# A change to a kernel

A Trainium2 kernel in raw Bass. Each change is traced through the code before it is run; then its result is given, and at the end why.

## The inputs

The reference program's inputs, by name, type and shape:

~~~text
x: float32 [1250, 1024]
src: int32 [40000]
dst: int32 [40000]
L0_gnn_W1: float32 [1024, 1500]
L0_gnn_b1: float32 [1500]
L0_gnn_W2: float32 [1500, 1024]
L0_gnn_b2: float32 [1024]
L0_ffn_W: float32 [1024, 1024]
L0_ffn_Wp: float32 [256, 1024]
L0_ffn_bp: float32 [256]
L0_ffn_sim: float32 [256, 4]
L0_ffn_temp: float32 [1]
L0_ffn_Wd0: float32 [1, 1024]
L0_ffn_Wu0: float32 [1024, 1]
L0_ffn_Wd1: float32 [2, 1024]
L0_ffn_Wu1: float32 [1024, 2]
L0_ffn_Wd2: float32 [4, 1024]
L0_ffn_Wu2: float32 [1024, 4]
L0_ffn_Wd3: float32 [8, 1024]
L0_ffn_Wu3: float32 [1024, 8]
~~~

## The kernel

This version passes the check below. Parts that the changes do not touch are left out, as marked.

~~~python
from contextlib import ExitStack
from math import ceil, floor, sqrt
import numpy as np
import concourse.bass as bass
from concourse import mybir
ALU = mybir.AluOpType
ACT = mybir.ActivationFunctionType
F32 = mybir.dt.float32
F16 = mybir.dt.float16
I32 = mybir.dt.int32
AX_X = mybir.AxisListType.X
P = 128
N = 1250
D = 1024
MID = 1500
E = 40000
PROJ = 256
RANKS = (1, 2, 4, 8)
NEXP = len(RANKS)
R = sum(RANKS)
PD = PROJ + R
CLAMP_MAX = float(np.log(1.0 / 0.01))
NT = -(-N // P)
FT = D // P
MT = -(-MID // P)
W = 16
NWIN = NT * P // W
SUP = 2 * W
NSUP = NT * P // SUP
SPT = P // SUP
KEYS = NT * W
NCH = -(-E // P)
CG = -(-NCH // P)
CROWS = CG * P
DSPLIT = [(0, 417), (417, 417), (834, 416)]
MIDP = MT * P
HALF = MIDP // 2
GP = 96
X_SCALE = 1024.0
ONE_PAIR = float(np.ones(2, np.float16).view(np.float32)[0])
T1_SCALE = 8.0
KG = 7
KRING = 4 * KG
SRING = 7 * KG
SLOTS = MT + 1
NG = -(-NCH // KG)
SPAN = 13
SKEYS = SPAN * NT
OVER = (SPAN - 1) * NT
OWN = SUP * NT
WBANK, WBANKS = 4, 4
WSLOTS = [1] * NWIN
WFIRST = list(range(NWIN + 1))
NSLOT = NWIN
def rows(t, n):
    return min(P, n - t * P)
REACH, REACH_0 = 4.8 / sqrt(E), 0.1 * P / E
BELOW, ABOVE, ROUND = 1.5, 0.5, 0.25
def chunk_ends():
    low, high = [], []
    for c in range(NCH):
        u = min((c + 1) * P / E, 1.0)
        a = REACH * sqrt(max(u - u * u, 1e-6)) + REACH_0
        low.append(max(0, ceil(N * max(u - a, 0.0) ** 2 - BELOW - ROUND)))
        high.append(min(N - 1, floor(N * (u + a) ** 2 + ABOVE + ROUND)))
    return low, high
LOW, HIGH = chunk_ends()
assert all((1 + sum(LOW[c] <= d <= HIGH[c] for c in range(NCH))) * P + 1 <= 2048 for d in range(N))
FIRST_CHUNK = [max(c for c in range(NCH) if LOW[c] < SUP * (u + 1)) for u in range(NSUP)]
LAST_CHUNK = [min(c for c in range(NCH) if HIGH[c] >= SUP * u) for u in range(NSUP)]
MARKS = sorted({c for c in range(NCH) if c % KG == 0 or c in LAST_CHUNK}, reverse=True)
def marks_to(c):
    return sum(1 for e in MARKS if e >= c)
def step_of(c):
    return NG - 1 - c // KG
def ended(u):
    return step_of(LAST_CHUNK[u])
FSLOT = 16
FBUFS = 3
NF = -(-NCH // FSLOT)
AHEAD = 2
def by_step(pairs):
    out = {NG: []}
    for step, item in pairs:
        out.setdefault(min(step, NG), []).append(item)
    return out
def by_vector(u):
    return u % 3 == 0 if u >= NSUP // 2 else u % 2 == 0
def taken_before(u, vector):
    return sum(1 for v in range(u, NSUP) if by_vector(v) == vector)
TAKE_V_AT = by_step((ended(u) + KRING // KG, u) for u in range(NSUP - 1, -1, -1) if by_vector(u))
TAKE_A_AT = by_step((ended(u) + 1, u) for u in range(NSUP - 1, -1, -1) if not by_vector(u))
JOIN_AT = by_step((ended(u) + 2, u) for u in range(NSUP - 2, -1, -1))
TAIL = 1
STATS_AT = by_step((3 + 2 * i, NT - 1 - i) for i in range(NT))
POOL_LO = 4
BATCHES = ((6, 10), (3, 6), (1, 3))
DEG_AT = by_step((ended(SPT * g) + 5, g) for g in range(NT - 1, 0, -1))
FACTOR_AT = {ended(SPT * b[0]) + 5: b for b in BATCHES}
VAL_AT = by_step((ended(SPT * b0) + 6 + b1 - 1 - g, g) for b0, b1 in BATCHES for g in range(b1 - 1, b0 - 1, -1))
HI_AT = by_step((ended(SPT * b0) + 8 + b1 - 1 - g, g) for b0, b1 in BATCHES for g in range(b1 - 1, b0 - 1, -1))
LO_AT = by_step((ended(SPT * b0) + 9 + 2 * (b1 - 1 - g), g) for b0, b1 in BATCHES
                for g in range(b1 - 1, max(b0, POOL_LO) - 1, -1))
SQ_A = 4
SIM_LATER = 5
SQ1_AT = {0: range(SQ_A, SQ_A + 4), 1: range(SQ_A + 4, SQ_A + 8), 2: range(SQ_A + 8, 2 * FT)}
W1_AT = {f: range(*v) for f, v in {3: (0, 3), 4: (3, 8), 5: (8, 12), 6: (12, 16)}.items()}
W2_AT = {7: (0, 1, 2), 8: (3, 4, 5), 9: (6, 7, 8), 10: (9, 10), 11: (11,)}
def build(nc, x, src_rows, dst_rows, ranges, line, member, W1, b1, W2, b2, WT, WpdT, bp, simT, temp, WuT, out):
    with ExitStack() as ctx:
        def sb(name, shape, dt):
            return ctx.enter_context(nc.sbuf_tensor(name, shape, dt))
        def sem(name):
            return ctx.enter_context(nc.semaphore(name))
        adj = sb("adj", [P, NT, NT * P], F16)
        arena2 = sb("arena2", [P, 2 * NT * D + NT * NT * P], F16)
        arena3 = sb("arena3", [P, SLOTS * 2048], F16)
        arena4 = sb("arena4", [P, 2 * NT * D], F16)
        class Carve:
            def __init__(self, arena, size):
                self.arena, self.at, self.size = arena, 0, size
            def take(self, n, dt=F16):
                words = n * (2 if dt != F16 else 1)
                v = self.arena[:, self.at:self.at + words]
                self.at += words
                assert self.at <= self.size, (self.at, self.size)
                return v if dt == F16 else v.bitcast(dt)
        A2, A3, A4 = 2 * NT * D + NT * NT * P, SLOTS * 2048, 2 * NT * D
        adj_flat = adj[:, :, :].rearrange("p t d -> p (t d)")
        pr = adj_flat[:, 0:2 * NT * PROJ].bitcast(F32).rearrange("p (t n) -> p t n", t=NT)
        extra = [adj_flat[:, 2 * NT * PROJ + 2 * D * i:2 * NT * PROJ + 2 * D * (i + 1)].bitcast(F32) for i in range(3)]
        c = Carve(arena2, A2)
        xs_hi = c.take(NT * D).rearrange("p (t f) -> p t f", t=NT)
        xs_lo = c.take(NT * D).rearrange("p (t f) -> p t f", t=NT)
        adj_rest = c.take(NT * NT * P).rearrange("p (t d) -> p t d", t=NT)
        c = Carve(arena2, A2)
        c.take(2 * NT * D)
        feat_words = c.take(FBUFS * FSLOT * P)
# ... lines 139 to 151 left out
        yT_lo = c.take(FT * NT * P).rearrange("p (k d) -> p k d", k=FT)
        wpd_lo = c.take(FT * PD + 8)[:, 0:FT * PD].rearrange("p (k n) -> p k n", k=FT)
        at = c.at
        rest2 = c.take(NT * NT * P).rearrange("p (t d) -> p t d", t=NT)
        c.at = at
        w_hi = c.take(FT * D).rearrange("p (k n) -> p k n", k=FT)
        c = Carve(arena4, A4)
        src_hot = c.take(SRING * P).rearrange("p (s n) -> p s n", s=SRING)
        at = c.at
        key_hot = c.take(KRING * SKEYS).rearrange("p (g s n) -> p g s n", s=KG, n=SKEYS)
        carry = c.take(NSUP * OVER).rearrange("p (u n) -> p u n", u=NSUP)
        feat = c.take(3 * CROWS).rearrange("p (j k e) -> p j k e", j=CG, k=3)
        keys = c.take(2 * CROWS).rearrange("p (h j e) -> p h j e", h=2, j=CG)
        slot_key = c.take(NG * KG * 2).rearrange("p (s two) -> p s two", two=2)
        key_iota = c.take(KEYS)
        place_row = c.take(NG * KG, I32)
        key_col = c.take(CROWS, F32)
        src_col = c.take(CROWS, F32)
        c = Carve(arena4, A4)
        c.take(at)
        dst_i, src_i, max_i, diff_i, up_i, low_i, sq_i = (c.take(CROWS, I32).rearrange("p (j e) -> p j e", j=CG)
                                                          for _ in range(7))
        key_slow = arena4[:, at:at + KEYS]
        c = Carve(arena4, A4)
        t1T = [c.take(FT * N).rearrange("p (k d) -> p k d", k=FT) for _ in range(2)]
        c = Carve(arena4, A4)
        z = [c.take(NT * D).rearrange("p (t f) -> p t f", t=NT) for _ in range(2)]
        c = Carve(arena4, A4)
        w_lo = c.take(FT * D).rearrange("p (k n) -> p k n", k=FT)
        g_rows = c.take(NT * GP).rearrange("p (t r) -> p t r", t=NT)
        gT = c.take(NT * P).rearrange("p (t d) -> p t d", t=NT)
# ... lines 183 to 188 left out
        stage = sb("stage", [P, 2, D], F32)
        junk = sb("junk", [P, D], mybir.dt.bfloat16)
        val = sb("val", [P, 2, 512], F32)
        row_bc = sb("row_bc", [P, 1280], F32)
        sim_bc = row_bc[:, 0:D].rearrange("p (e n) -> p e n", e=NEXP)
        bp_bc = row_bc[:, D:D + PROJ]
        ident = sb("ident", [P, P], F32)
        big16 = sb("big16", [P, 2 * P + 2], F16)
        ident16 = big16[:, P:2 * P]
        next_row, corner = big16[:, P + 1:2 * P + 1], big16[:, 1:P + 1]
        minus16 = sb("minus16", [P, P], F16)
        ones = sb("ones", [P, P], F32)
        ones16 = sb("ones16", [P, 2], F16)
        line16 = sb("line16", [P, P], F16)
        win_key = sb("win_key", [P, NWIN], F32)
        flag_i = sb("flag_i", [1, 2], I32)
        ends16 = sb("ends16", [P, 2 * CG], F16)
        place16 = sb("place16", [P, CG + 1], F16)
        ends_i = sb("ends_i", [P, 4 * CG], I32)
        cols = sb("cols", [P, 256], F32)
        used_cols = [0]
        def col(n):
            used_cols[0] += n
            assert used_cols[0] <= 256
            return cols[:, used_cols[0] - n:used_cols[0]]
# ... lines 214 to 224 left out
        b1c, b1s = col(MT), col(MT)
        small = sb("small", [P, 320], F32)
        used_small = [0]
        def sm(n):
            used_small[0] += n
            assert used_small[0] <= 320
            return small[:, used_small[0] - n:used_small[0]]
        w1_ss, w2_ss, w_ss, wpd_ss = sm(2 * FT), sm(MT), sm(FT), sm(FT)
        t1_ss, h_ss = sm(3 * FT), sm(3 * MT)
# ... lines 234 to 239 left out
        Z_, G_ = B1_, T1_
        C_H, C_P, C_B, C_L = range(4)
        gate = sb("gate", [P, 13, NT, NEXP], F32)
# ... lines 243 to 246 left out
        psum = ctx.enter_context(nc.psum_tensor("psum", [P, 8 * 512], F32))
        bank = [psum[:, i * 512:(i + 1) * 512] for i in range(8)]
        score = [psum[:, i * 512:(i + 2) * 512] for i in (0, 2)]
        rest_dram = nc.dram_tensor("adj_rest_dram", (P, NT * NT * P), F16, kind="Internal").ap()
        S = {}
        class Sems:
            def __getitem__(self, name):
                if name not in S:
                    S[name] = sem(name)
                return S[name]
        S_ = Sems()
# ... lines 258 to 263 left out
            def __init__(self, eng, s):
                self.eng, self.s, self.n = eng, S_[s], 0
            def __call__(self, ins):
                self.n += 1
                ins.then_inc(self.s, 1)
                self.eng.wait_ge(self.s, self.n)
# ... lines 270 to 284 left out
        at_buffer, before = [], []
# ... lines 286 to 292 left out
        def loaded(eng, i):
            b, number = at_buffer[i]
            eng.wait_ge(stage_in[b], 16 * number)
            return buffers[b]
        def stage_freed(eng, i):
            if loads[i][0] == "sq":
                eng.wait_ge(S_["stage_sq"], squares[i + 1])
            else:
                eng.wait_ge(S_["stage_lo"], i + 1 - squares[i + 1])
        def places(a, k, c0):
            if a == "W1":
                v = arena3[:, :].rearrange("p (s h k n) -> p s h k n", s=SLOTS, h=2, k=FT)
                q = slice(1 + c0 // P, 1 + (c0 + HALF) // P)
                return v[:, q, 0, k, :], v[:, q, 1, k, :], W1_
            if a == "W2":
                return w2_slot[k][:, 0, :], w2_slot[k][:, 1, :], W2_
            if a == "Wpd":
                return wpd_hi[:, k, :], wpd_lo[:, k, :], PD_
            return w_hi[:, k, :], w_lo[:, k, :], WW_
        def invert_root(eng, link, square, out, tmp, power=None, root=None):
            if root is None:
                link(eng.tensor_tensor(out, square, power, ALU.pow))
            else:
                link(eng.reciprocal(out, root))
            link(eng.tensor_tensor(tmp, out, out, ALU.mult))
            link(eng.tensor_tensor(tmp, tmp, square, ALU.mult))
            link(eng.tensor_scalar(tmp, tmp, -0.5, 1.5, ALU.mult, ALU.add))
            link(eng.tensor_tensor(out, out, tmp, ALU.mult))
        def scales(eng, link, c):
            link(eng.tensor_tensor(xscale[:, c], isd[:, c], rstd[:, c], ALU.mult))
            link(eng.tensor_scalar(xscale[:, c], xscale[:, c], X_SCALE, None, ALU.mult))
            return eng.tensor_tensor(xbias[:, c], xscale[:, c], nmean[:, c], ALU.mult)
        def wbank(u):
            return bank[WBANK + u % WBANKS]
        def own_part(b):
            return b[:, OVER:OVER + OWN].rearrange("p (d t) -> p t d", t=NT)
        def adj_window(u):
            return adj[:, :, bass.ds(u * SUP, SUP)]
        def rest_window(u):
            return adj_rest[:, :, bass.ds(u * SUP, SUP)]
        def slow_window(b):
            return b[:, 0:OWN].rearrange("p (d t) -> p t d", t=NT)
        NCONST = 7
        block = ctx.enter_context(nc.Block())
        @block.sync
        def _(sp):
            sp.dma_start(dst_i[:], dst_rows.rearrange("(j p) e -> p j e", p=P)).then_inc(S_["dst_in"], 16)
            sp.dma_start(src_i[:], src_rows.rearrange("(j p) e -> p j e", p=P)).then_inc(S_["src_in"], 16)
            sp.dma_start(line16[:], line).then_inc(S_["line_in"], 16)
            def load_x(t):
                m = rows(t, N)
                sp.dma_start(x_raw[0:m, t, :], x[t * P:t * P + m, :]).then_inc(x_in[t], 16)
            def load_features(q):
                r = (NF - 1 - q) * FSLOT
                for k in (2, 0, 1):
                    sp.dma_start(feat_rows[k:k + 1, q % FBUFS, :], feat[r % P:r % P + FSLOT, r // P, k, :])\
                        .then_inc(feat_in[q % FBUFS], 16)
            def load(i):
                kind, a, k, c0, n = loads[i]
                b = at_buffer[i][0]
                if before[i] is not None:
                    stage_freed(sp, before[i])
                elif b >= 2:
                    sp.wait_ge(S_["o_mm"], NT)
                m = rows(k, nrows[a])
                sp.dma_start(buffers[b][0:m, 0:n], dram[a][k * P:k * P + m, c0:c0 + n])\
                    .then_inc(stage_in[b], 16)
            load_x(NT - 1)
            load_x(NT - 2)
            sp.wait_ge(S_["feat_ones"], 1)
            sp.wait_ge(S_["feat_made_a"], 2)
            sp.wait_ge(S_["feat_made_v"], 1)
            for q in range(FBUFS):
                load_features(q)
            for t in range(NT - 3, -1, -1):
                load_x(t)
            for i in range(2):
                load(i)
            sp.wait_ge(S_["flag_set"], 1)
            bad = sp.value_load(flag_i[0:1, 0:1], min_val=0, max_val=P)
            with sp.If(bad == 0):
                for q in range(FBUFS, NF):
                    sp.wait_ge(S_["score_made"], step_of(FSLOT * (NF - 1 - (q - FBUFS))) + 1)
                    load_features(q)
            with sp.Else():
                sp.wait_ge(S_["flag_set"], 1)
            second_x = [i for i, l in enumerate(loads) if l[:2] == ("split", "Wpd")][2]
            for i in range(2, len(loads)):
                if i == second_x:
                    sp.wait_ge(S_["z_mm"], NT)
                    for t in range(NT):
                        m = rows(t, N)
                        sp.dma_start(x2[0:m, t, :], x[t * P:t * P + m, :]).then_inc(xr_in[t], 16)
                load(i)
        @block.gpsimd
        def _(gp):
# ... lines 389 to 395 left out
            for o, v in ((ones16[:], 1.0), (ones[:], 1.0), (place16[:], 0.0)):
                gp.memset(o, v).then_inc(S_["consts"], 1)
            gp.wait_ge(S_["cleared"], 1)
            rlink = Link(gp, "link_r")
            rlink(gp.iota(number, [[P, CG]], base=1, channel_multiplier=1, allow_small_or_imprecise_dtypes=True))
# ... lines 401 to 403 left out
            rlink(gp.tensor_scalar(reach, reach, 1e-6, None, ALU.max))
            gp.wait_ge(S_["cleared"], 5)
            rlink(gp.tensor_tensor(low_end, reach, minus_half[:, 0, 0:CG], ALU.pow))
            rlink(gp.tensor_tensor(reach, reach, low_end, ALU.mult))
# ... lines 408 to 419 left out
            for o, pattern in ((win_key[:], [[KEYS, NWIN]]),):
                gp.iota(o, pattern, base=0, channel_multiplier=0,
                        allow_small_or_imprecise_dtypes=True).then_inc(S_["consts"], 1)
            gp.wait_ge(S_["cleared"], 7)
            gp.dma_start(b1c, b1).then_inc(S_["b1_in"], 16)
            def source_lo(g):
                m = rows(g, N)
                gp.wait_ge(S_["xhi_made"], NT - g)
                gp.tensor_tensor(xs_lo[0:m, g, :], x_raw[0:m, g, :], xs_hi[0:m, g, :], ALU.subtract)\
                    .then_inc(S_["xlo_made"], 1)
            def x_val(g):
                m = rows(g, N)
                gp.tensor_scalar(x_raw[0:m, g, :], x_raw[0:m, g, :], xscale[0:m, g:g + 1], xbias[0:m, g:g + 1],
                                 ALU.mult, ALU.add).then_inc(S_["xval_made"], 1)
            def factors(glink, g0, g1):
                n, c = g1 - g0, slice(g0, g1)
                gp.wait_ge(S_["bn_made"], NT - (g0 if g0 >= 3 else 0))
                gp.wait_ge(S_["degree_out"], NT - g0)
                glink(gp.tensor_scalar(degv[:, c], degv[:, c], 1.0, None, ALU.max))
                invert_root(gp, glink, xsq[:, :, c], xinv[:, :, c], ntmp[:, :, 0:n], minus_half[:, :, 0:n])
                glink(scales(gp, glink, c))
                if g0 == TAIL:
                    t = slice(0, TAIL)
                    invert_root(gp, glink, xsq[:, 0, t], xinv[:, 0, t], ntmp[:, 0, t], minus_half[:, 0, t])
            def join(u):
                gp.wait_ge(S_["adj_v"], taken_before(u, True))
                gp.wait_ge(S_["adj_a"], taken_before(u, False))
                a = adj[:, :, u * SUP + SUP - SPAN + 1:u * SUP + SUP]
                gp.tensor_tensor(a, a, carry[:, u + 1, :].rearrange("p (d t) -> p t d", t=NT), ALU.add)\
                    .then_inc(S_["joined"], 1)
# ... lines 450 to 506 left out
            for j in range(2):
                c = slice(j * 512, (j + 1) * 512)
                gp.wait_ge(S_["res_made"], NT + j)
                gp.dma_start(out[t * P:t * P + m, c], res[t % 2][0:m, c]).then_inc(out_done[t % 2], 16)
            gp.wait_ge(out_done[(t + 1) % 2], 16 * (NT // 2))
            gp.wait_ge(out_done[t % 2], 16 * (NT // 2 + 1))
        @block.vector
        def _(dve):
            V = nc.vector
            link = Link(dve, "link_v")
            V.memset(cols[:], 0.0).then_inc(S_["cleared"], 1)
            dve.wait_ge(S_["cleared"], 1)
            V.memset(pair_one, ONE_PAIR).then_inc(S_["cleared"], 1)
            for o, v in ((eps_c, 1e-5), (minus_half, -0.5), (xsq, 1.0)):
                V.memset(o, v).then_inc(S_["cleared"], 1)
            for o in (small[:], gate[:]):
                V.memset(o, 0.0).then_inc(S_["cleared"], 1)
            dve.wait_ge(S_["dst_in"], 16)
            link(V.scalar_tensor_tensor(max_i, dst_i, float(NWIN * W), dst_i, ALU.is_lt, ALU.mult))
            V.tensor_reduce(cmax, max_i, AX_X, ALU.max)
            link(V.tensor_reduce(cmin, dst_i, AX_X, ALU.min))
            V.tensor_copy(ends16[:], ends).then_inc(S_["ends_made"], 1)
            dve.wait_ge(S_["src_in"], 16)
            V.tensor_scalar(low_i, src_i, P - 1, None, ALU.bitwise_and).then_inc(S_["sources_cut"], 1)
            dve.wait_ge(S_["sources_cut"], 1)
            V.tensor_tensor(sq_i, low_i, low_i, ALU.mult).then_inc(S_["sources_cut"], 1)
            V.tensor_scalar(over13, cmax, float(SPAN - 1), None, ALU.subtract)
            V.tensor_copy(ends_i[:, 0:CG], cmax)
            V.tensor_scalar(up_i, src_i, P.bit_length() - 1, None, ALU.logical_shift_right)
            dve.wait_ge(S_["sources_cut"], 2)
            dve.wait_ge(S_["feat_made_a"], 1)
# ... lines 538 to 560 left out
            def x_val(g):
                m = rows(g, N)
                V.tensor_scalar(x_raw[0:m, g, :], x_raw[0:m, g, :], xscale[0:m, g:g + 1], xbias[0:m, g:g + 1],
                                ALU.mult, ALU.add).then_inc(S_["xval_made_v"], 1)
            def source_lo(g):
                m = rows(g, N)
                dve.wait_ge(S_["xhi_made"], NT - g)
                V.tensor_tensor(xs_lo[0:m, g, :], x_raw[0:m, g, :], xs_hi[0:m, g, :], ALU.subtract)\
                    .then_inc(S_["xlo_made_v"], 1)
            def x_stats(t, link):
                m = rows(t, N)
                dve.wait_ge(x_in[t], 16)
                for j in range(2):
                    ins = V.bn_stats(stats[0:m, 6 * j:6 * j + 6], x_raw[0:m, t, j * 512:(j + 1) * 512])
                link(ins)
                link(V.bn_aggr(mv[0:m, :], stats[0:m, :].rearrange("p (a b) -> p a b", a=2)))
                V.tensor_scalar(nmean[0:m, t:t + 1], mv[0:m, 0:1], -1.0, None, ALU.mult)
                V.tensor_scalar(xsq[0:m, 0, t:t + 1], mv[0:m, 1:2], 1e-5, None, ALU.add).then_inc(S_["bn_made"], 1)
            def isd_diagonals(q):
                j = 2 - q
                if q < 2:
                    dve.wait_ge(S_["xval_made"], NT - SPT * j)
                else:
                    dve.wait_ge(S_["bcast_made"], 1)
                for i in range(4 * j, min(4 * j + 4, NT)):
                    ins = V.tensor_scalar(val[:, q % 2, (i % 4) * P:(i % 4 + 1) * P], ident[:], isd[:, i:i + 1],
                                          None, ALU.mult)
                ins.then_inc(S_["diag_made"], 1)
            def short_path():
# ... lines 590 to 598 left out
                def take(u):
                    dve.wait_ge(S_["mains_done"], marks_to(LAST_CHUNK[u]))
                    ins = V.tensor_copy(adj_window(u), own_part(wbank(u)))
                    if u:
                        ins = V.tensor_copy(carry[:, u, :], wbank(u)[:, 0:OVER])
                    ins.then_inc(S_["adj_v"], 1)
                for st in range(NG):
# ... lines 606 to 608 left out
                    if st >= KRING // KG:
                        dve.wait_ge(S_["mains_done"], marks_to(KG * (NG - 1 - (st - KRING // KG))))
                    for u in TAKE_V_AT.get(st, ()):
                        take(u)
# ... lines 613 to 626 left out
            def long_path():
# ... lines 628 to 638 left out
                with dve.Fori(0, NWIN) as w:
                    with dve.Fori(0, NCH) as c:
                        dve.wait_ge(S_["slow_used"], w * NCH + c + 1)
                        V.tensor_scalar(src_hot[:, 0, :], key_iota[:, 0:P], src_col[:, bass.ds(c, 1)], None,
                                        ALU.is_equal)
# ... lines 644 to 688 left out
            def split_lo(i):
                kind, a, k, c0, n = loads[i]
                m = rows(k, nrows[a])
                dve.wait_ge(S_["stage_hi"], i + 1 - squares[i + 1])
                hi, lo, p = places(a, k, c0)
                src = buffers[at_buffer[i][0]][0:m, 0:n]
                if a == "W1":
                    src = src.rearrange("p (s n) -> p s n", n=P)
                V.scalar_tensor_tensor(lo[0:m], src, pw[0:m, p:p + 1], hi[0:m], ALU.mult, ALU.subtract)\
                    .then_inc(S_["stage_lo"], 1)
            def norms_ready(n):
                dve.wait_ge(S_["norm_done"], n)
            def t1_val(i):
                f, (n0, n) = i // 3, DSPLIT[i % 3]
                if i % 3 == 0:
                    dve.wait_ge(S_["t1_mm"], f + 1)
                if i == 0:
                    dve.wait_ge(S_["bcast_used"], 3)
                if i >= 2:
                    dve.wait_ge(S_["t1_lo"], i - 1)
                V.tensor_tensor(val[:, i % 2, 0:n], bank[3 * (f % 2) + i % 3][:, 0:n], row_bc[:, n0:n0 + n], ALU.mult)\
                    .then_inc(S_["t1_val"], 1)
            def t1_lo(i):
                f, (n0, n) = i // 3, DSPLIT[i % 3]
                dve.wait_ge(S_["t1_hi"], i + 1)
                V.tensor_tensor(t1T[1][:, f, n0:n0 + n], val[:, i % 2, 0:n], t1T[0][:, f, n0:n0 + n], ALU.subtract)\
                    .then_inc(S_["t1_lo"], 1)
# ... lines 716 to 801 left out
            def yT_lo_tile(t):
                m = rows(t, N)
                for j in range(2):
                    dve.wait_ge(S_["yt_hi"], 2 * t + j + 1)
                    V.tensor_tensor(yT_lo[:, 4 * j:4 * j + 4, t * P:t * P + m],
                                    bank[6 + j][:, :].rearrange("p (k d) -> p k d", k=4)[:, :, 0:m],
                                    yT_hi[:, 4 * j:4 * j + 4, t * P:t * P + m], ALU.subtract)\
                        .then_inc(S_["yt_lo"], 1)
# ... lines 810 to 826 left out
            def sim_products(t):
                m = rows(t, N)
                dve.wait_ge(S_["p_val"], t + 1)
                for e in range(NEXP):
                    if t:
                        dve.wait_ge(S_["dots_made"], NEXP * (t - 1) + e + 1)
                    V.tensor_tensor_reduce(out=scratch[0:m, e, :], in0=pr[0:m, t, :], in1=sim_bc[0:m, e, :],
                                           scale=1.0, scalar=0.0, op0=ALU.mult, op1=ALU.add,
                                           accum_out=dots[0:m, t, e:e + 1]).then_inc(S_["dots_made"], 1)
# ... lines 836 to 860 left out
            def each(v):
                return v.unsqueeze(2).to_broadcast([P, NT, NEXP])
# ... lines 863 to 923 left out
        def _(act):
            A = nc.scalar.activation
            link = Link(act, "link_a")
            last_note = [None]
            def note_free():
                if last_note[0]:
                    act.wait_ge(S_[last_note[0][0]], last_note[0][1])
            def noted(name, value):
                last_note[0] = (name, value)
            def square(i):
                kind, a, k, c0, n = loads[i]
                m = rows(k, nrows[a])
                ss = {"W1": w1_ss, "W2": w2_ss, "W": w_ss, "Wpd": wpd_ss}[a]
                q = 2 * k + c0 // HALF if a == "W1" else k
                src = loaded(act, i)
                note_free()
                A(junk[0:m, 0:n], src[0:m, 0:n], ACT.Square, accum_out=ss[0:m, q:q + 1])\
                    .then_inc(S_["stage_sq"], 1)
                noted("stage_sq", squares[i + 1])
            def add_up(q, v):
                note_free()
                last_note[0] = None
                return A(junk[:, 0:v.shape[1]], v, ACT.Copy, accum_out=sums[:, q:q + 1])
            def norm(n, q0, q1):
                act.wait_ge(S_["norm_sum"], n)
                A(norms[:, q0:q1], bank[7][:, 0:q1 - q0], ACT.Sqrt).then_inc(S_["norm_done"], 1)
            def split_hi(i):
                kind, a, k, c0, n = loads[i]
                m = rows(k, nrows[a])
                hi, lo, p = places(a, k, c0)
                src = loaded(act, i)[0:m, 0:n]
                if a == "W1":
                    src = src.rearrange("p (s n) -> p s n", n=P)
                A(hi[0:m], src, ACT.Copy, scale=pw[0:m, p:p + 1]).then_inc(S_["stage_hi"], 1)
            def degree_out(g, d):
                act.wait_ge(S_["deg_done"], NT - g)
                if g < TAIL:
                    A(last_root[:, g:g + 1], d, ACT.Sqrt)
                A(degv[:, g:g + 1], d, ACT.Copy).then_inc(S_["degree_out"], 1)
            def source_hi(g):
                m = rows(g, N)
                if g >= TAIL:
                    act.wait_ge(S_["xval_made"], NT - g)
                else:
                    act.wait_ge(S_["xval_made_v"], TAIL - g)
                A(xs_hi[0:m, g, :], x_raw[0:m, g, :], ACT.Copy).then_inc(S_["xhi_made"], 1)
            def take(u):
                act.wait_ge(S_["mains_done"], marks_to(LAST_CHUNK[u]))
                A(adj_window(u), own_part(wbank(u)), ACT.Copy)
                A(carry[:, u, :], wbank(u)[:, 0:OVER], ACT.Copy).then_inc(S_["adj_a"], 1)
            def take_rest(u, from_bank, number):
                act.wait_ge(S_["sub_done"], number)
                A(rest_window(u), slow_window(from_bank), ACT.Copy).then_inc(S_["rest_made"], 1)
            act.wait_ge(S_["cleared"], 5)
            A(warm, eps_c, ACT.Sqrt)
            words = feat_words.bitcast(F32)
            A(words, pair_one.to_broadcast([P, FBUFS * FSLOT * P // 2]), ACT.Copy).then_inc(S_["feat_ones"], 1)
            act.wait_ge(S_["sources_cut"], 1)
            A(feat[:, :, 0, :], low_i, ACT.Square).then_inc(S_["feat_made_a"], 1)
            A(feat[:, :, 2, :], low_i, ACT.Copy).then_inc(S_["feat_made_a"], 1)
            act.wait_ge(S_["places_turned"], 1)
            A(place_row[0:1, :], bank[5][0:1, 0:NG * KG], ACT.Copy, scale=2.0).then_inc(S_["places_made"], 1)
            act.wait_ge(S_["flag_set"], 1)
            bad = act.value_load(flag_i[0:1, 0:1], min_val=0, max_val=P)
            with act.If(bad == 0):
                def source_hots(st):
                    g = NG - 1 - st
                    n = min(KG, NCH - KG * g)
                    if st >= SRING // KG:
                        act.wait_ge(S_["mains_done"], marks_to(KG * (NG - 1 - (st - SRING // KG))))
                    act.wait_ge(S_["score_made"], st + 1)
                    q = KG * st % SRING
                    A(src_hot[:, q:q + n, :].rearrange("p s n -> p (s n)"), score[st % 2][:, 0:n * P], ACT.Relu)\
                        .then_inc(S_["src_made"], 1)
                    for t in DEG_AT.get(st, ()):
                        degree_out(t, score[st % 2][:, KG * P + t:KG * P + t + 1])
                act.wait_ge(S_["turned"], 1)
                act.wait_ge(S_["slot_keys_v"], 1)
                A(slot_key[:, 0:2 * P, :], bank[4][:, 0:2 * P].unsqueeze(2).to_broadcast([P, 2 * P, 2]), ACT.Copy)\
                    .then_inc(S_["slot_keys_a"], 1)
                for g in range(AHEAD):
                    source_hots(g)
                for st in range(NG):
                    for u in TAKE_A_AT.get(st, ()):
                        take(u)
                    if st + AHEAD < NG:
                        source_hots(st + AHEAD)
                    for g in HI_AT.get(st, ()):
                        source_hi(g)
                for u in TAKE_A_AT[NG]:
                    take(u)
                for g in HI_AT[NG]:
                    source_hi(g)
                for i in range(2):
# ... lines 1018 to 1023 left out
            with act.Else():
# ... lines 1025 to 1027 left out
                with act.Fori(0, NT) as g:
                    for j in range(SPT):
                        act.wait_ge(S_["win_done"], SPT * g + j + 1)
                        A(adj_window(SPT * g + j), slow_window(bank[j]), ACT.Copy).then_inc(S_["slow_taken"], 1)
                        take_rest(SPT * g + j, bank[j], SPT * g + j + 1)
                for i in range(2):
# ... lines 1034 to 1042 left out
            for q in range(3):
                j = 2 - q
                act.wait_ge(S_["bcast_made"], q + 1)
                n = min(512, NT * P - 512 * j)
                A(row_bc[:, 512 * j:512 * j + n], bank[7 - q % 2][:, 0:n], ACT.Copy, scale=T1_SCALE / X_SCALE)\
                    .then_inc(S_["bcast_used"], 1)
            n1 = [i for i, l in enumerate(loads) if l[0] == "split" and l[1] == "W1"]
            for f in range(FT):
                for j in range(3):
                    i, (n0, n) = 3 * f + j, DSPLIT[j]
                    act.wait_ge(S_["t1_val"], i + 1)
                    A(t1T[0][:, f, n0:n0 + n], val[:, i % 2, 0:n], ACT.Copy).then_inc(S_["t1_hi"], 1)
                    act.wait_ge(S_["t1_hi"], i + 1)
                    note_free()
# ... lines 1057 to 1079 left out
            for mt in range(MT):
# ... lines 1081 to 1085 left out
                for j in range(3):
# ... lines 1087 to 1089 left out
                    A(val[0:m, i % 2, 0:n], bank[3 * (mt % 2) + j][0:m, 0:n], ACT.Relu, bias=b1s[0:m, mt:mt + 1],
                      scale=coef[0:m, C_H:C_H + 1]).then_inc(S_["h_val"], 1)
                    act.wait_ge(S_["h_val"], i + 1)
                    A(hT[0][0:m, mt, n0:n0 + n], val[0:m, i % 2, 0:n], ACT.Copy).then_inc(S_["h_hi"], 1)
                    act.wait_ge(S_["h_hi"], i + 1)
                    note_free()
# ... lines 1096 to 1118 left out
            for t in range(NT):
# ... lines 1120 to 1123 left out
                for j in range(2):
# ... lines 1125 to 1129 left out
                    act.wait_ge(S_["z_val"], i + 1)
                    A(z[0][0:m, t, j * 512:(j + 1) * 512], val[0:m, i % 2, :], ACT.Copy).then_inc(S_["z_hi"], 1)
                if t < 4:
                    for k in (2 * t, 2 * t + 1):
# ... lines 1134 to 1143 left out
            def yT_hi_tile(t):
                m = rows(t, N)
                for j in range(2):
                    act.wait_ge(S_["yt_mm"], 2 * t + j + 1)
                    A(yT_hi[:, 4 * j:4 * j + 4, t * P:t * P + m],
                      bank[6 + j][:, :].rearrange("p (k d) -> p k d", k=4)[:, :, 0:m], ACT.Copy)\
                        .then_inc(S_["yt_hi"], 1)
            npd = [i for i, l in enumerate(loads) if l[0] == "split" and l[1] == "Wpd"]
            for t in range(NT):
# ... lines 1153 to 1156 left out
                if t == 0:
                    act.wait_ge(S_["z_lo"], 2 * NT)
                else:
                    act.wait_ge(S_["yt_mm"], 2 * t)
                A(val[0:m, :, :].rearrange("p a b -> p (a b)"), x2[0:m, t, :], ACT.Identity, bias=lnr[0:m, 3:4],
                  scale=lnr[0:m, 2:3]).then_inc(S_["y_made"], 1)
                if t >= 1:
                    yT_hi_tile(t - 1)
# ... lines 1165 to 1188 left out
                    act.wait_ge(S_["wu_in"], 48)
                    note_free()
                    A(junk[0:R, 0:D], wu_raw[0:R, :], ACT.Square, accum_out=sums[0:R, WU_:WU_ + 1])\
                        .then_inc(S_["norm_in"], 1)
                    noted("norm_in", 6)
            norm(6, WU_, WU_ + 1)
            act.wait_ge(S_["p_sq"], NT)
            A(pnorm, pss, ACT.Sqrt).then_inc(S_["p_norm"], 1)
            A(tempe, tempv, ACT.Exp).then_inc(S_["temp_exp"], 1)
            act.wait_ge(S_["exp_in"], 1)
            A(ex, logit, ACT.Exp).then_inc(S_["exp_out"], 1)
        @block.tensor
        def _(pe):
            T = nc.tensor
            pe.wait_ge(S_["consts"], NCONST - 1)
            pe.wait_ge(S_["cleared"], 7)
            pe.wait_ge(S_["ends_made"], 1)
            T.matmul(bank[6][:, 0:2 * CG], next_row, ends16[:], start=True, stop=False, skip_group_check=True)
            T.matmul(bank[6][:, 0:2 * CG].rearrange("p (k j) -> p k j", k=2)[:, :, 0:CG - 1], corner,
                     ends16[:].rearrange("p (k j) -> p k j", k=2)[:, :, 1:CG], start=False, stop=True,
                     skip_group_check=True).then_inc(S_["shifted"], 1)
            pe.wait_ge(S_["odd_made"], 1)
            T.matmul(bank[7][0:1, 0:1], badc[:, 0:1], ones[:, 0:1], start=True, stop=True).then_inc(S_["flag_sum"], 1)
            pe.wait_ge(S_["keys_ready"], 1)
            for j in range(CG):
                ins = T.matmul(bank[4][:, j * P:(j + 1) * P], keys[:, 0, j, :], ident16, start=True, stop=True)
            ins.then_inc(S_["turned"], 1)
            pe.wait_ge(S_["places_cut"], 1)
            for j in range(CG):
                ins = T.matmul(bank[5][0:1, j * P:(j + 1) * P], place16[:, j:j + 1], ident16, start=True, stop=True)
            ins.then_inc(S_["places_turned"], 1)
            def close_slow(b, i, t):
                T.matmul(slow_window(b)[:, bass.ds(t, 1), :], ident16, ident16[:, i * SUP:(i + 1) * SUP],
                         start=False, stop=True, skip_group_check=True).then_inc(S_["win_done"], 1)
            def subtract(u, b):
                T.matmul(slow_window(b), minus16[:], adj_window(u), start=False, stop=True,
                         skip_group_check=True).then_inc(S_["sub_done"], 1)
            def degrees(g, parts, d):
                for i, a in enumerate(parts):
                    for t in range(NT):
                        ins = T.matmul(d, a[:, t, g * P:(g + 1) * P], ones16[:, 0:1], start=(i == 0 and t == 0),
                                       stop=(i == len(parts) - 1 and t == NT - 1))
                ins.then_inc(S_["deg_done"], 1)
            def t1_part(f, t, js, first, last):
                m = rows(t, N)
                for p, xp in enumerate((xs_hi, xs_lo)):
                    for j in js:
                        n0, n = DSPLIT[j]
                        ins = T.matmul(bank[3 * (f % 2) + j][:, 0:n], xp[0:m, t, f * P:(f + 1) * P],
                                       adj[0:m, t, n0:n0 + n], start=(first and p == 0), stop=(last and p == 1),
                                       skip_group_check=True)
                return ins
            def sources_ready(t):
                if t >= POOL_LO:
                    pe.wait_ge(S_["xlo_made"], NT - t)
                else:
                    pe.wait_ge(S_["xlo_made_v"], POOL_LO - t)
            def broadcast(q):
                j = 2 - q
                pe.wait_ge(S_["diag_made"], q + 1)
                for i in range(4 * j, min(4 * j + 4, NT)):
                    k = (i % 4) * P
                    ins = T.matmul(bank[7 - q % 2][:, k:k + P], ones[:], val[:, q % 2, k:k + P], start=True, stop=True)
                ins.then_inc(S_["bcast_made"], 1)
            pe.wait_ge(S_["flag_set"], 1)
            bad = pe.value_load(flag_i[0:1, 0:1], min_val=0, max_val=P)
            with pe.If(bad == 0):
                place = [[pe.alloc_register(f"place{h}_{i}") for i in range(KG)] for h in range(2)]
                def scores(st):
                    g = NG - 1 - st
                    if st >= 2:
                        pe.wait_ge(S_["src_made"], st - 1)
                    for t in DEG_AT.get(st - 2, ()):
                        pe.wait_ge(S_["degree_out"], NT - t)
                    for t in DEG_AT.get(st, ()):
                        pe.wait_ge(S_["joined"], NSUP - 1 - SPT * t)
                        degrees(t, (adj,), score[st % 2][:, KG * P + t:KG * P + t + 1])
                    for c in range(min(KG * g + KG, NCH) - 1, KG * g - 1, -1):
                        k = c % KG * P
                        q, f = NF - 1 - c // FSLOT, c % FSLOT * P
                        if c in (NCH - 1, KG * g + KG - 1) or f == (FSLOT - 1) * P:
                            pe.wait_ge(feat_in[q % FBUFS], 48 * (q // FBUFS + 1))
                        ins = T.matmul(score[st % 2][:, k:k + P], feat_rows[:, q % FBUFS, f:f + P], line16[:],
                                       start=True, stop=True)
                    ins.then_inc(S_["score_made"], 1)
                def open_window(u):
                    if u + WBANKS < NSUP:
                        pe.wait_ge(S_["adj_v"], taken_before(u + WBANKS, True))
                        pe.wait_ge(S_["adj_a"], taken_before(u + WBANKS, False))
                    if u == NSUP - WBANKS:
                        pe.wait_ge(S_["slot_keys_v"], 1)
                        pe.wait_ge(S_["slot_keys_a"], 1)
                    for lo, hi in ((0, OVER), (OWN, OVER + OWN)) if u < NSUP - 2 else ((0, OVER + OWN),):
                        T.matmul(wbank(u)[:, lo:hi], ident16, zero16[:, lo:hi], start=(lo == 0), stop=False,
                                 skip_group_check=True)
                    T.matmul(own_part(wbank(u))[:, u // SPT, :], ident16,
                             ident16[:, u % SPT * SUP:(u % SPT + 1) * SUP], start=False, stop=False,
                             skip_group_check=True)
                pe.wait_ge(S_["line_in"], 16)
                for st in range(AHEAD):
                    scores(st)
                pe.wait_ge(S_["places_made"], 1)
                pe.load(place[0][0:NCH - KG * (NG - 1)], place_row[0:1, KG * (NG - 1):NCH])
                for st in range(NG):
                    g = NG - 1 - st
                    n = min(KG, NCH - KG * g)
                    if st + AHEAD < NG:
                        scores(st + AHEAD)
                    at = [pe.snap(r, min_val=512 * WBANK, max_val=512 * (WBANK + WBANKS - 1) + NT * (SUP - 1))
                          for r in place[st % 2][0:n]]
                    if g:
                        pe.load(place[(st + 1) % 2], place_row[0:1, KG * (g - 1):KG * g])
                    pe.wait_ge(S_["src_made"], st + 1)
                    pe.wait_ge(S_["key_made"], st + 1)
                    for i in range(n - 1, -1, -1):
                        c = KG * g + i
                        for u in range(NSUP - 1, -1, -1):
                            if FIRST_CHUNK[u] == c:
                                open_window(u)
                        ins = T.matmul(psum[:, bass.ds(at[i], SKEYS)], src_hot[:, KG * st % SRING + i, :],
                                       key_hot[:, st % (KRING // KG), i, :], start=False, stop=False,
                                       skip_group_check=True)
                        if c in MARKS:
                            ins.then_inc(S_["mains_done"], 1)
                pe.wait_ge(S_["joined"], NSUP - 1 - DSPLIT[1][0] // SUP)
                for t in (9, 8):
                    sources_ready(t)
# ... lines 1316 to 1323 left out
            with pe.Else():
                pe.wait_ge(S_["feat_made_a"], 2)
                pe.wait_ge(S_["slow_keys"], 1)
                pe.wait_ge(S_["places_made"], 1)
                for i, parts in enumerate(((keys[:, 0], keys[:, 1]), (feat[:, :, 2],))):
                    for j in range(CG):
# ... lines 1330 to 1334 left out
                def slow_windows(g):
                    for j in range(SPT):
# ... lines 1337 to 1339 left out
                        for h in range(2):
                            with pe.Fori(0, NCH) as c:
                                pe.wait_ge(S_["slow_made"], (2 * u + h) * NCH + c + 1)
                                T.matmul(bank[j][:, h * KEYS:(h + 1) * KEYS], src_hot[:, 0, :], key_slow,
                                         start=False, stop=True, skip_group_check=True).then_inc(S_["slow_used"], 1)
# ... lines 1345 to 1359 left out
            def norm_mm(n, q0, q1):
                pe.wait_ge(S_["norm_in"], n)
                if n == 1:
                    pe.wait_ge(S_["bcast_used"], 3)
                else:
                    pe.wait_ge(S_["norm_done"], n - 1)
                T.matmul(bank[7][:, 0:q1 - q0], ones[:], sums[:, q0:q1], start=True, stop=True)\
                    .then_inc(S_["norm_sum"], 1)
            def t1_rest(f):
                with pe.If(big > 0):
                    for t in range(NT):
                        m = rows(t, N)
                        for xp in (xs_hi, xs_lo):
                            for j, (n0, n) in enumerate(DSPLIT):
                                T.matmul(bank[3 * (f % 2) + j][:, 0:n], xp[0:m, t, f * P:(f + 1) * P],
                                         adj_rest[0:m, t, n0:n0 + n], start=False, stop=False, skip_group_check=True)
# ... lines 1376 to 1430 left out
            for t in range(NT):
# ... lines 1432 to 1436 left out
                for k in range(MT):
                    K = rows(k, MID)
# ... lines 1439 to 1464 left out
            def conv2(t, s, a, first, last):
                m, K = rows(t, N), rows(s, N)
                for p in range(2):
                    for j in range(2):
                        ins = T.matmul(bank[2 * ((t + 1) % 3) + j][0:m, :], a[0:K, s, t * P:t * P + m],
                                       z[p][0:K, s, j * 512:(j + 1) * 512], start=(first and p == 0),
                                       stop=(last and p == 1), skip_group_check=True)
                return ins
# ... lines 1473 to 1489 left out
            def project(t):
                m = rows(t, N)
                b = bank[(t + 4) % 6]
                pe.wait_ge(S_["x2_done"], min(NT, 8 + t // 2))
                if t >= 6:
                    pe.wait_ge(S_["p_used"], t - 5)
                pe.wait_ge(S_["yt_lo"], 2 * t + 2)
                for k in range(FT):
                    for q, (yp, wp) in enumerate(((yT_hi, wpd_hi), (yT_hi, wpd_lo), (yT_lo, wpd_hi))):
                        ins = T.matmul(b[0:m, 0:PD], yp[:, k, t * P:t * P + m], wp[:, k, :],
                                       start=(k == 0 and q == 0), stop=(k == FT - 1 and q == 2))
                ins.then_inc(S_["p_mm"], 1)
# ... lines 1502 to 1528 left out
            def low_rank(t):
                m = rows(t, N)
                q0 = 4 * ((t + 1) % 2)
                if t >= 4:
                    pe.wait_ge(S_["res_half"], 2 * (t - 1))
                elif t >= 2:
                    pe.wait_ge(S_["res_made"], t - 1)
                for j in range(2):
                    ins = T.matmul(bank[q0 + 2 + j][0:m, :], gT[0:GP, t, 0:m], wu[0:GP, j * 512:(j + 1) * 512],
                                   start=True, stop=True)
                ins.then_inc(S_["l_mm"], 1)
# ... lines 1540 to 1555 left out
def square_line():
    l = np.arange(P)
    out = np.zeros((P, P), np.float16)
    out[0], out[1], out[2], out[3], out[4] = -1, -1, 2 * l, -(l * l // 16 * 16), 1 - l * l % 16
    return out
def slot_members():
    out = np.zeros((NWIN + 1, NSLOT + 1), np.float16)
    out[:NWIN, NSLOT] = -KEYS * np.arange(NWIN)
    for w in range(NWIN):
        out[w, WFIRST[w]:WFIRST[w + 1]] = 1
        out[NWIN, WFIRST[w]:WFIRST[w + 1]] = np.arange(WSLOTS[w])
    return out
def kernel(**inputs):
# ... lines 1569 to 1591 left out
    args = [nc.dram_tensor("in_" + k, v.shape, mybir.dt.from_np(v.dtype), kind="ExternalInput").ap()
            for k, v in arrays.items()]
    o = nc.dram_tensor("out", (N, D), F32, kind="ExternalOutput").ap()
# ... lines 1595 to 1598 left out
~~~

## The check

Each version is built for the chip and then run in the instruction-level simulator with its race detector on. The run must end, and the outputs must be finite and agree with the reference within bounds. A version can fail by a data race, a semaphore race, a deadlock, NaN or inf, wrong values, a read of memory that it has not written, or a refusal by the build. The simulator fills memory that was never written with NaN and refuses most reads of bytes that still belong to an earlier tile.

## Change 1, to the kernel above

~~~diff
--- before.py
+++ after.py
@@ -8,6 +8,7 @@
 F32 = mybir.dt.float32
 F16 = mybir.dt.float16
 I32 = mybir.dt.int32
+I16 = mybir.dt.int16
 AX_X = mybir.AxisListType.X
 P = 128
 N = 1250
@@ -40,6 +41,7 @@
 ONE_PAIR = float(np.ones(2, np.float16).view(np.float32)[0])
 T1_SCALE = 8.0
 KG = 7
+KROW = 8
 KRING = 4 * KG
 SRING = 7 * KG
 SLOTS = MT + 1
@@ -120,7 +122,7 @@
             def __init__(self, arena, size):
                 self.arena, self.at, self.size = arena, 0, size
             def take(self, n, dt=F16):
-                words = n * (2 if dt != F16 else 1)
+                words = n * (1 if dt in (F16, I16) else 2)
                 v = self.arena[:, self.at:self.at + words]
                 self.at += words
                 assert self.at <= self.size, (self.at, self.size)
@@ -164,7 +166,8 @@
         keys = c.take(2 * CROWS).rearrange("p (h j e) -> p h j e", h=2, j=CG)
         slot_key = c.take(NG * KG * 2).rearrange("p (s two) -> p s two", two=2)
         key_iota = c.take(KEYS)
-        place_row = c.take(NG * KG, I32)
+        c.at = -(-c.at // 8) * 8
+        place_row = c.take(NG * KROW, I16).rearrange("p (g i) -> p g i", i=KROW)
         key_col = c.take(CROWS, F32)
         src_col = c.take(CROWS, F32)
         c = Carve(arena4, A4)
@@ -982,7 +985,8 @@
             A(feat[:, :, 0, :], low_i, ACT.Square).then_inc(S_["feat_made_a"], 1)
             A(feat[:, :, 2, :], low_i, ACT.Copy).then_inc(S_["feat_made_a"], 1)
             act.wait_ge(S_["places_turned"], 1)
-            A(place_row[0:1, :], bank[5][0:1, 0:NG * KG], ACT.Copy, scale=2.0).then_inc(S_["places_made"], 1)
+            A(place_row[0:1, :, 0:KG], bank[5][0:1, 0:NG * KG].rearrange("p (g i) -> p g i", i=KG), ACT.Copy, scale=2.0)\
+                .then_inc(S_["places_made"], 1)
             act.wait_ge(S_["flag_set"], 1)
             bad = act.value_load(flag_i[0:1, 0:1], min_val=0, max_val=P)
             with act.If(bad == 0):
@@ -1253,7 +1257,7 @@
             pe.wait_ge(S_["flag_set"], 1)
             bad = pe.value_load(flag_i[0:1, 0:1], min_val=0, max_val=P)
             with pe.If(bad == 0):
-                place = [[pe.alloc_register(f"place{h}_{i}") for i in range(KG)] for h in range(2)]
+                place = [[pe.alloc_register(f"place{h}_{i}") for i in range(KROW)] for h in range(2)]
                 def scores(st):
                     g = NG - 1 - st
                     if st >= 2:
@@ -1288,7 +1292,7 @@
                 for st in range(AHEAD):
                     scores(st)
                 pe.wait_ge(S_["places_made"], 1)
-                pe.load(place[0][0:NCH - KG * (NG - 1)], place_row[0:1, KG * (NG - 1):NCH])
+                pe.load(place[0], place_row[0:1, NG - 1, :])
                 for st in range(NG):
                     g = NG - 1 - st
                     n = min(KG, NCH - KG * g)
@@ -1297,7 +1301,7 @@
                     at = [pe.snap(r, min_val=512 * WBANK, max_val=512 * (WBANK + WBANKS - 1) + NT * (SUP - 1))
                           for r in place[st % 2][0:n]]
                     if g:
-                        pe.load(place[(st + 1) % 2], place_row[0:1, KG * (g - 1):KG * g])
+                        pe.load(place[(st + 1) % 2], place_row[0:1, g - 1, :])
                     pe.wait_ge(S_["src_made"], st + 1)
                     pe.wait_ge(S_["key_made"], st + 1)
                     for i in range(n - 1, -1, -1):
~~~

### Trace

1. The diff, hunk by hunk.
   - `I16` is a new dtype name.
   - `KROW = 8` is a new constant.
   - `Carve.take` counts one fp16 word per I16 element and two for I32 or F32.
   - `place_row` goes from `NG * KG` int32 to `NG * KROW` int16, viewed [P, 45, 8], after `c.at` is rounded up to a multiple of 8. `key_col` and `src_col` move.
   - The ScalarE copy out of bank 5 writes `place_row[0:1, :, 0:KG]`. Semaphore `places_made` is unchanged.
   - Each of the two register lists on the tensor queue holds 8 registers instead of 7.
   - The first `pe.load` takes row `NG - 1`, and the loop's `pe.load` takes row `g - 1`.

2. Constants. NCH = ceil(40000/128) = 313, CG = 3, CROWS = 384, NG = ceil(313/7) = 45. NT = 10, KEYS = 160, SKEYS = 130, OVER = 120, NSUP = 40. The old row held 315 int32 (630 words). The new one holds 360 int16 (360 words).

3. `take`. Could another caller change size? F16 gives 1 as before, while F32 and I32 give 2 as before. Only I16 is new. The return path bitcasts for any dtype other than F16, and fp16 to int16 keeps the element count, so the slice has 360 elements. 360 = 45 * 8 fits the rearrange.

4. The arena4 layout in words:
   - `src_hot` 49*128 = 6272, so `at` = 6272.
   - `key_hot` 28*130 = 3640 ends at 9912.
   - `carry` 40*120 = 4800 ends at 14712.
   - `feat` 1152 ends at 15864.
   - `keys` 768 ends at 16632.
   - `slot_key` 630 ends at 17262.
   - `key_iota` 160 ends at 17422.
   - Rounding gives 17424, and `place_row` ends at 17784.
   - `key_col` ends at 18552 and `src_col` at 19320.

   The arena has 20480 words. The old layout ended at 19588, so the new one is shorter.

5. Alignment. `place_row` starts 34848 bytes into the arena, a multiple of 16, and each row of 8 int16 is 16 bytes. `key_col` starts at word 17784 and `src_col` at 18552, both even, so the F32 bitcasts land on 4-byte offsets. The Trainium skill's SBUF page asks only for a start at a multiple of the element size, and this holds.

6. Do the moved columns meet another view of the arena? `dst_i` to `sq_i` cover 6272 to 6272 + 7*768 = 11648, below 17424. `key_slow` covers 6272 to 6432. The later carves, `t1T`, `z` and `w_lo`, are phase reuses. `t1T` needs 2*8*1250 = 20000 words, so it covered old and new places alike. The last `pe.load` precedes the final main matmuls, whose results are needed before T1 values exist. The tensor queue issues its T1 matmuls after the window loop, and ScalarE writes `t1T[0]` after `t1_val`, which itself waits on `t1_mm`. The load is therefore long over.

7. The write. The source `bank[5][0:1, 0:315]` is viewed [1, 45, 7], and the destination is [1, 45, 7] with row step 8. Source column 7g + i lands at row g, column i, which is chunk 7g + i. The tensor queue filled bank 5 columns 0 to 383 with three matmuls of 128 columns, and `act.wait_ge(S_["places_turned"], 1)` orders them. All 315 are written, including 313 and 314. ScalarE reads fp32 PSUM and writes SBUF with a dtype conversion, as the int32 version did. The narrow-write hazard concerns PSUM outputs, and this output is SBUF.

8. Does a place fit int16? The snap bound is 512*7 + 10*31 = 3894, with minimum 2048. Both are below 32767. The halves are at most 1947, exact in fp16, and doubling in fp32 is exact. Conversion to int16 keeps the value. Slots 313 and 314 are loaded but never used, because n = 313 - 308 = 5 there.

9. The reads.
   - First: `pe.load(place[0], place_row[0:1, 44, :])` gives eight registers and eight elements, chunks 308 to 314 plus a pad.
   - Step 0: g = 44, n = 5, `at` snaps `place[0][0:5]`, then row 43 goes to `place[1]`, chunks 301 to 307 plus a pad.
   - Step 22: g = 22, `place[0]`, n = 7, and row 21 loads into `place[1]`.
   - Step 44: g = 0, `place[0]`, chunks 0 to 6, with no further load.

   The index maps match the old slices `KG*(g-1):KG*g`. The snap still stands before the load into the other list, so no live register is overwritten.

10. The pad. Who writes column 7 of each row? The copy writes only 0:KG. No printed line writes words 17424 to 17784 otherwise, since step 6 puts the integer staging below 11648. Every load thus reads two bytes that hold the simulator's fill. Is that a failing read? Here the bytes are taken as int16 into a register, where any pattern is a plain integer. `place[h][7]` is never snapped, because the slice is `[0:n]` with n at most 7, and no bound is attached to the load itself. The arena is a plain `sb` allocation, so the bytes belong to the same tensor and are in bounds. What remains is whether the simulator objects to an integer fill read by a register load. The check as described names the NaN fill, and an int16 cannot be NaN. This stays a real residual risk.

11. Is the new load legal? Eight registers match eight contiguous elements on one partition. Whether a register load accepts a 2-byte dtype, and extends it rather than taking raw words, is not stated by the Trainium skill. All places are positive, so sign or zero extension gives the same value. Two more registers are allocated on the tensor queue. The printed code shows no limit.

12. Ordering. `pe.wait_ge(S_["places_made"], 1)` stands before the first load, and the increment is on the one copy that writes all rows. No increments were added or removed, and the `else` branch's wait on `places_made` still gets its 1. The left-out parts of `long_path`, `short_path` and `base` may use `key_col` and `src_col`, but through their names, which follow the move.

13. Weighing. Layout, range, indices and ordering all close. The riskiest new access is the pad element in `place_row[0:1, g - 1, :]`. It is closed by `for r in place[st % 2][0:n]`, which never uses the eighth register. Behind it stand the legality of an int16 register load and a possible uninitialised-read complaint. A pass is the likelier forecast.

Verdict before the run: it passes the check (chance of passing: 66 in 100).

### Result

The version read memory that it had not written, or went out of bounds.

~~~text
RuntimeError: Attempt to read data for sbuf tensor arena4 (id: 9) accessed memory that's partially uninitialized
~~~

## Trying a fix

Step 10 found it: ScalarE writes only seven of the eight int16 in each `place_row` row, and `pe.load` reads all eight, so arena4 is "partially uninitialized". Its never-snapped argument does not help, because the load itself reads the pad. Column 7 needs a write before `places_made`.

~~~diff
--- before.py
+++ after.py
@@ -986,4 +986,6 @@
             A(feat[:, :, 2, :], low_i, ACT.Copy).then_inc(S_["feat_made_a"], 1)
             act.wait_ge(S_["places_turned"], 1)
+            A(place_row[0:1, :, KG:KROW], bank[5][0:1, 0:NG * KG].rearrange("p (g i) -> p g i", i=KG)[:, :, 0:KROW - KG],
+              ACT.Copy, scale=2.0)
             A(place_row[0:1, :, 0:KG], bank[5][0:1, 0:NG * KG].rearrange("p (g i) -> p g i", i=KG), ACT.Copy, scale=2.0)\
                 .then_inc(S_["places_made"], 1)
~~~

The new copy fills the 45 pads from written bank 5 columns. It stands before the copy that raises `places_made`, as the first copy in ScalarE's `take` stands before `adj_a`, so the count stays 1 and the loads come after both. No space is added. The two outputs are disjoint. The remaining risk is the one of step 11: how a register load treats int16, which the first fault may have hidden. Chance of passing: 82 in 100.

The patched version passed the check.

The run confirms that the pad was the unwritten part and that an int16 register load of eight elements passes this check; no chip ran it. The fault is cured: the 45 pads are written before `places_made`. They hold copies of other places, which nothing uses, so the results stay the same. The patch gives up nothing of the change and adds one ScalarE instruction, with no new wait.

## Why change 1 failed

Under the stated check a register load of unwritten SBUF bytes fails, whatever their dtype and whether or not the value is used afterwards. By the code a chip would only carry an unused value in the eighth register (not run).

Before the change the loads took `KG * (g - 1):KG * g`, or 5 elements first. The one ScalarE copy had written all of these, and the row had no pad.

The trace in hindsight. Step 10 went wrong. It found that "Every load thus reads two bytes that hold the simulator's fill", then weighed the fill only as a NaN: "an int16 cannot be NaN". The check lists a read of memory that the version has not written as a failure of its own, apart from NaN. Its sentence "No printed line writes words 17424 to 17784 otherwise" is also too wide: VectorE's `t1_lo` writes `t1T[1]`, which covers words 10000 to 20000, but by step 6 only after the last `pe.load`, so it cannot fill the pad in time. Comparing `place_row[0:1, NG - 1, :]` with `place_row[0:1, :, 0:KG]` was enough to settle it before the run.

Step 13 repeated the fault by calling the access closed by `for r in place[st % 2][0:n]`. That line governs which register is used, not which bytes `pe.load` reads.

The layout sums of step 4, the range in step 8 and the row indices of step 9 recount correctly. The worry in step 11 about a 2-byte register load is not borne out: the patched version keeps that load and passed.

To carry over. When a buffer's rows are padded and a load is widened to the whole row, check that some instruction writes the pad bytes before that load. A value that is never used afterwards does not excuse the read under this check.
